# A change to a kernel

A Trainium2 kernel in Tile for eight cores. Each change is traced through the code before it is run; then its result is given, and at the end why.

## The inputs

From the reference program:

~~~python
kernel_name = 'mk_sandwich_d1_jaxref_r4_15874d'
~~~

The reference program's inputs, by name, type and shape, before any split over the cores:

~~~text
L0_attn_x: bfloat16 [4, 512, 1024]
L0_attn_w_qkv: bfloat16 [1536, 1024]
L0_attn_b_qkv: bfloat16 [1536]
L0_attn_w_o: bfloat16 [1024, 1024]
L0_attn_b_o: bfloat16 [1024]
L0_ffn_gate_w: bfloat16 [8, 1024]
L0_ffn_base_w: bfloat16 [1024, 1024]
L0_ffn_base_b: bfloat16 [1024]
L0_ffn_lora_A: bfloat16 [8, 16, 1024]
L0_ffn_lora_B: bfloat16 [8, 1024, 16]
~~~

## The kernel

This version passes the check below.

~~~python
import math
from contextlib import ExitStack
import ml_dtypes
import numpy as np
import concourse.bass as bass
import concourse.tile as tile
from concourse import mybir
from concourse.kernels.custom_comms.operand import DstId, remote_transfer
from concourse.libnrt import (
    PhysicalAddress,
    get_dma_mask_from_physical,
    logical_to_physical_core_id,
)
BF = mybir.dt.bfloat16
F32 = mybir.dt.float32
ACT = mybir.ActivationFunctionType
ALU = mybir.AluOpType
AX = mybir.AxisListType
GROUPS = [list(range(8))]
EPS = 1e-5
def input_shard_spec():
    return {
        "L0_attn_x": (("core_a", "core_b"), None, None),
        "L0_attn_w_o": (("core_a", "core_b", "hbm"), None),
        "L0_ffn_base_w": (("core_a", "core_b", "hbm"), None),
        "L0_ffn_lora_A": (("core_a", "core_b", "hbm"), None, None),
        "L0_ffn_lora_B": (None, ("core_a", "core_b", "hbm"), None),
    }
def _consts():
    p = np.arange(128)
    t = np.arange(512)
    inv = 1.0 / 10000.0 ** (np.arange(0, 32, 2, dtype=np.float32) / 32)
    ang = t[None, :].astype(np.float32) * inv[(p % 32) // 2][:, None]
    cos = np.cos(ang)
    sin = np.sin(ang) * np.where(p % 2 == 0, -1.0, 1.0)[:, None]
    perm = np.zeros((128, 128), np.float32)
    perm[p ^ 1, p] = 1.0
    ident = np.eye(128, dtype=np.float32)
    mask = np.zeros((128, 512), np.float32)
    mask[:, 384:] = np.where(p[None, :] > p[:, None], -1e30, 0.0)
    sel = np.zeros((128, 4, 128), np.float32)
    for j in range(4):
        sel[32 * j, j, :] = -1.0
    blk = (p[:, None] // 32 == np.arange(4)[None, :]).astype(np.float32)
    ones = np.ones((128, 128), np.float32)
    parts = [ident, perm, ones, cos, sin, blk, mask, sel.reshape(128, 512)]
    return np.concatenate(parts, 1).astype(ml_dtypes.bfloat16)
C_ID, C_PERM, C_ONE, C_COS, C_SIN, C_BLK, C_END = np.cumsum(
    [0, 128, 128, 128, 512, 512, 4]
).tolist()
SAFE = 63.0
def kernel(tc, ins, outs):
    nc = tc.nc
    out = outs[0]
    x = ins["L0_attn_x"]
    w_qkv, b_qkv = ins["L0_attn_w_qkv"], ins["L0_attn_b_qkv"]
    w_o, b_o = ins["L0_attn_w_o"], ins["L0_attn_b_o"]
    gate_w = ins["L0_ffn_gate_w"]
    base_w, base_b = ins["L0_ffn_base_w"], ins["L0_ffn_base_b"]
    lora_A, lora_B = ins["L0_ffn_lora_A"], ins["L0_ffn_lora_B"]
    scale = 1.0 / math.sqrt(32.0)
    of = out.rearrange("b s d -> (b s) d")
    ctab = nc.inline_tensor(_consts(), name="ctab")
    hs_sp = nc.sync.partition_id() % 2
    hs_pl = nc.gpsimd.partition_id() % 2
    with (
        tc.sbuf_pool(name="sb", bufs=1) as sb,
        tc.psum_pool(name="ps", bufs=2) as ps,
        nc.allow_low_precision("bf16 intermediates"),
        nc.allow_non_contiguous_dma("small weights"),
        ExitStack() as es,
        ExitStack() as early,
    ):
        ea = early.enter_context(tc.sbuf_pool(name="ea", bufs=1))
        wk = early.enter_context(tc.sbuf_pool(name="wk", bufs=2))
        nc.scalar.preload_act_table_set("natural_log_exp_and_others")
        xs = ea.tile([128, 4, 1024], BF, name="xs")
        ct = sb.tile([128, C_END], BF, name="ct")
        wq = ea.tile([128, 6, 1024], BF, name="wq")
        wor = ea.tile([128, 1024], BF, name="wor")
        wbs = ea.tile([128, 1024], BF, name="wbs")
        las = ea.tile([16, 1024], BF, name="las")
        lbs = ea.tile([128, 8, 16], BF, name="lbs")
        gws = ea.tile([8, 1024], BF, name="gws")
        brq = ea.tile([1, 768], BF, name="brq")
        brow = ea.tile([1, 512], BF, name="brow")
        brows = sb.tile([128, 2, 1024], BF, name="brows")
        xo = sb.tile([128, 2, 1024], BF, name="xo")
        def load_x(t, eng):
            eng.dma_start(out=xs[:, t, :], in_=x[0, t * 128 : (t + 1) * 128, :])
        def load_q(g):
            rows = w_qkv[bass.ds(hs_sp * 512, 512), :]
            nc.sync.dma_start(
                out=wq[:, g, :],
                in_=rows.rearrange("(j g d) i -> g j d i", j=4, g=4)[g],
            )
        epst = sb.tile([128, 1], F32, name="epst")
        warm = ea.tile([128, 512], BF, name="warm")
        nc.gpsimd.memset(warm[:], 1.0)
        nc.gpsimd.memset(epst[:], EPS)
        minus = sb.tile([128, 128], BF, name="minus")
        nc.gpsimd.memset(minus[:], -1.0)
        load_x(0, nc.sync)
        load_x(1, nc.scalar)
        nc.scalar.dma_start(out=ct[:, 0:C_COS], in_=ctab[:, 0:C_COS])
        load_x(2, nc.sync)
        load_x(3, nc.scalar)
        for i in range(2):
            nc.sync.dma_start(
                out=wq[:, 4 + i, :],
                in_=w_qkv[bass.ds(hs_sp * 128 + 1024 + 256 * i, 128), :],
            )
        load_q(0)
        nc.sync.dma_start(out=ct[:, C_COS:], in_=ctab[:, C_COS:C_END])
        for g in range(1, 4):
            load_q(g)
        nc.sync.dma_start(out=wor[:], in_=w_o[:, :])
        nc.sync.dma_start(out=wbs[:], in_=base_w[:, :])
        nc.sync.dma_start(
            out=xo[:],
            in_=x[0, bass.ds(hs_sp * 256, 256), :].rearrange("(t p) d -> p t d", t=2),
        )
        nc.gpsimd.dma_start(
            out=brq[:, 0:512], in_=b_qkv[bass.ds(hs_pl * 512, 512)].unsqueeze(0)
        )
        for i in range(2):
            nc.gpsimd.dma_start(
                out=brq[:, 512 + 128 * i : 640 + 128 * i],
                in_=b_qkv[bass.ds(hs_pl * 128 + 1024 + 256 * i, 128)].unsqueeze(0),
            )
        nc.gpsimd.dma_start(out=las[:], in_=lora_A[0, :, :])
        nc.gpsimd.dma_start(out=gws[:], in_=gate_w[:, :])
        nc.gpsimd.dma_start(out=lbs[:], in_=lora_B[:, :, :].rearrange("e o r -> o e r"))
        for i, b in enumerate((b_o, base_b)):
            nc.gpsimd.dma_start(
                out=brows[:, i, :], in_=b[:].unsqueeze(0).to_broadcast([128, 1024])
            )
        ident = ct[:, C_ID : C_ID + 128]
        pack_o = ea.tile([128, 1024], BF, name="pack_o")
        pack_f = ea.tile([128, 1280], BF, name="pack_f")
        ag_o = sb.tile([128, 8, 1024], BF, name="ag_o")
        ag_f = sb.tile([128, 8, 1280], BF, name="ag_f")
        xa = sb.tile([128, 4, 256], BF, name="xa")
        senders = (1, 2, 4, 5, 3, 6, 7)
        gath = [
            sb.tile([128, 1024], BF, name=f"gath{t}_{r}")
            for t in range(2)
            for r in senders
        ]
        cc = es.enter_context(
            tc.collective(
                replica_groups=GROUPS,
                shared_outs=[ag_o[:], ag_f[:]]
                + [xa[:]]
                + [a[:] for a in gath],
                sems=17,
            )
        )
        s_ago, s_agf = cc.sems[0:2]
        s_xa, s_out = cc.sems[2], cc.sems[3:17]
        def mm(o, l, r, start=True, stop=True):
            nc.tensor.matmul(o, l, r, start=start, stop=stop, skip_group_check=True)
        def rsqrt(var, scl, name):
            rs = wk.tile([128, 2], F32, name="rs_" + name)
            nc.scalar.activation(
                out=rs[:, 0:1], in_=var, func=ACT.Ln, bias=epst[:], scale=scl
            )
            nc.scalar.activation(
                out=rs[:, 1:2], in_=rs[:, 0:1], func=ACT.Exp, scale=-0.5
            )
            return rs[:, 1:2]
        def ln_stats(halves, name):
            st = wk.tile([128, 2, 6], F32, name="st_" + name)
            for i, h in enumerate(halves):
                nc.vector.bn_stats(out=st[:, i, :], in_=h)
            mv = wk.tile([128, 2], F32, name="mv_" + name)
            nc.vector.bn_aggr(out=mv[:], in_=st[:].rearrange("p a b -> p (a b)"))
            return mv[:, 0:1], rsqrt(mv[:, 1:2], 1.0, name)
        kz = [ea.tile([128, 512], BF, name=f"kz{j}") for j in range(4)]
        wos = ea.tile([128, 2, 4, 128], BF, name="wos")
        iota = sb.tile([128, 8], F32, name="iota")
        xT = ea.tile([128, 8, 512], BF, name="xT")
        wqT = [ea.tile([128, 8, 128], BF, name=f"wqT{i}") for i in range(6)]
        vs = ea.tile([128, 4, 4, 33], BF, name="vs")
        bcol = sb.tile([128, 6], F32, name="bcol")
        qk = [ea.tile([128, 512], BF, name=f"qk{g}") for g in range(4)]
        sq = [ea.tile([128, 512], BF, name=f"sq{g}") for g in range(5)]
        cosT, sinT = ct[:, C_COS : C_COS + 512], ct[:, C_SIN : C_SIN + 512]
        def evac(eng, dst, src):
            if eng == "act":
                nc.scalar.copy(out=dst, in_=src)
            else:
                nc.vector.tensor_copy(out=dst, in_=src)
        def turn(src, dst, eng, tag="t"):
            pt = ps.tile(
                [128, 8, 128], BF, name="pt", tag=tag,
                bufs={"t": 2, "big": 3}.get(tag, 1),
            )
            for kt in range(8):
                nc.tensor.transpose(pt[:, kt, :], src(kt), ident)
            evac(eng, dst, pt[:])
        def turn_q(i, eng, tag="t"):
            turn(lambda kt: wq[:, i, kt * 128 : (kt + 1) * 128], wqT[i][:], eng, tag)
        xl, mr = {}, {}
        def stats1(t):
            mr[t] = ln_stats([xs[:, t, 0:512], xs[:, t, 512:1024]], "ln1")
        def half_stats1(t, h):
            if h == 0:
                mr[t] = wk.tile([128, 2, 6], F32, name="st_ln1")
            nc.vector.bn_stats(
                out=mr[t][:, h, :], in_=xs[:, t, h * 512 : (h + 1) * 512]
            )
            if h == 1:
                mv = wk.tile([128, 2], F32, name="mv_ln1")
                nc.vector.bn_aggr(out=mv[:], in_=mr[t][:].rearrange("p a b -> p (a b)"))
                mr[t] = mv[:, 0:1], rsqrt(mv[:, 1:2], 1.0, "ln1")
        def stats1_act(t):
            junk = wk.tile([128, 1024], BF, name="junk", bufs=1)
            acc = wk.tile([128, 3], F32, name="acc")
            nc.scalar.activation(
                out=junk[:], in_=xs[:, t, :], func=ACT.Identity, accum_out=acc[:, 0:1]
            )
            nc.scalar.mul(out=acc[:, 1:2], in_=acc[:, 0:1], mul=-1.0 / 1024)
            yield
            nc.scalar.activation(
                out=junk[:], in_=xs[:, t, :], func=ACT.Square, bias=acc[:, 1:2],
                accum_out=acc[:, 2:3],
            )
            mr[t] = acc[:, 1:2], rsqrt(acc[:, 2:3], 1.0 / 1024, "ln1")
        def norm1(t, negated=False):
            xl[t] = wk.tile([128, 1024], BF, name="xl")
            nc.vector.tensor_scalar(
                out=xl[t][:], in0=xs[:, t, :], scalar1=mr[t][0], scalar2=mr[t][1],
                op0=ALU.add if negated else ALU.subtract, op1=ALU.mult,
            )
        def turn_x(t, eng, tag="t"):
            turn(
                lambda kt: xl[t][:, kt * 128 : (kt + 1) * 128],
                xT[:, :, t * 128 : (t + 1) * 128], eng, tag,
            )
        def proj_mm(pq, g, h, first):
            hs = slice(h * 256, (h + 1) * 256)
            for kt in range(8):
                mm(pq[:, hs], wqT[g][:, kt, :], xT[:, kt, hs], first and kt == 0, kt == 7)
        def rope_in(pq, g, eng):
            qb = wk.tile([128, 512], BF, name="qb", bufs=3)
            if eng == "act":
                nc.scalar.activation(
                    out=qb[:], in_=pq, func=ACT.Identity, bias=bcol[:, g : g + 1]
                )
            else:
                nc.vector.tensor_scalar(
                    out=qb[:], in0=pq, scalar1=bcol[:, g : g + 1], scalar2=None,
                    op0=ALU.add,
                )
            return qb
        def rope_turn(qb):
            pr = ps.tile([128, 512], F32, name="pr", tag="t")
            mm(pr[:], ct[:, C_PERM : C_PERM + 128], qb[:])
            return pr
        def rope_cos(qb, eng):
            t1 = wk.tile([128, 512], BF, name="t1", bufs=3)
            eng.tensor_mul(out=t1[:], in0=qb[:], in1=cosT)
            return t1
        def rope_sin(pr):
            t2 = wk.tile([128, 512], BF, name="t2", bufs=3)
            nc.vector.tensor_mul(out=t2[:], in0=pr[:], in1=sinT)
            return t2
        def rope_sum(g, t1, t2, js=None):
            if g < 4:
                nc.vector.tensor_add(out=qk[g][:], in0=t1[:], in1=t2[:])
                return
            for j in js:
                r = slice(32 * j, 32 * j + 32)
                nc.vector.tensor_add(out=kz[j][r, :], in0=t1[r, :], in1=t2[r, :])
        def square(g, qb, eng=nc.gpsimd):
            eng.tensor_mul(out=sq[g][:], in0=qb[:], in1=qb[:])
        wbc = ea.tile([128, 1024], BF, name="wbc")
        def centre():
            st = wk.tile([128, 2, 6], F32, name="st_b")
            for i in range(2):
                nc.vector.bn_stats(out=st[:, i, :], in_=wbs[:, i * 512 : (i + 1) * 512])
            mv = wk.tile([128, 2], F32, name="mv_b")
            nc.vector.bn_aggr(out=mv[:], in_=st[:].rearrange("p a b -> p (a b)"))
            nc.vector.tensor_scalar(
                out=wbc[:], in0=wbs[:], scalar1=mv[:, 0:1], scalar2=None,
                op0=ALU.subtract,
            )
        def big():
            return ps.tile([128, 512], F32, name="pqb", tag="big", bufs=3)[:]
        with tc.manual_schedule(
            engines={
                mybir.EngineType.PE, mybir.EngineType.Activation,
                mybir.EngineType.DVE, mybir.EngineType.Pool,
            }
        ):
            hs_pe = nc.tensor.partition_id() % 2
            wz = ps.tile([128, 512], F32, name="wz", tag="t")
            for i in range(7):
                mm(wz[:], warm[:, 0:128], warm[:])
            nc.gpsimd.tensor_copy(
                out=brow[:].rearrange("p (g j d) -> p g j d", j=4, g=4),
                in_=brq[:, 0:512].rearrange("p (j g d) -> p g j d", j=4, g=4),
            )
            for j in range(4):
                nc.gpsimd.memset(kz[j][:], 0.0)
            nc.gpsimd.memset(vs[:, :, :, 32], 1.0)
            nc.gpsimd.iota(
                iota[:], pattern=[[1, 8]], base=0, channel_multiplier=0,
                allow_small_or_imprecise_dtypes=True,
            )
            def idle(n):
                wz = ps.tile([128, 512], F32, name="wz", tag="t")
                for i in range(n):
                    mm(wz[:], warm[:, 0:128], warm[:])
            one = stats1_act(1)
            next(one)
            stats1(0)
            next(one, None)
            half_stats1(2, 0)
            norm1(0)
            half_stats1(2, 1)
            turn_x(0, "act")
            half_stats1(3, 0)
            norm1(1, True)
            half_stats1(3, 1)
            norm1(2)
            norm1(3)
            turn_q(4, "dve", "o0")
            turn_x(1, "act")
            turn_x(2, "act", "big")
            turn_q(0, "act", "o1")
            turn_x(3, "dve", "u")
            pb = ps.tile([128, 6], F32, name="pb", tag="t")
            one1 = ct[0:1, C_ONE : C_ONE + 1]
            pqk, pq0 = big(), [big(), big()]
            proj_mm(pqk, 4, 0, True)
            for g in range(4):
                mm(pb[:, g : g + 1], brow[:, g * 128 : (g + 1) * 128], one1)
            for i in range(2):
                mm(pb[:, 4 + i : 5 + i], brq[:, 512 + 128 * i : 640 + 128 * i], one1)
            nc.vector.tensor_copy(out=bcol[:], in_=pb[:])
            proj_mm(pqk, 4, 1, False)
            qbk = rope_in(pqk, 4, "act")
            t1k = rope_cos(qbk, nc.gpsimd)
            half = [slice(h * 256, (h + 1) * 256) for h in range(2)]
            qb0, t1q, t2q = (
                wk.tile([128, 512], BF, name=n, bufs=3) for n in ("qb", "t1", "t2")
            )
            def rope_half(h):
                nc.scalar.activation(
                    out=qb0[:, half[h]], in_=pq0[h][:, half[h]], func=ACT.Identity,
                    bias=bcol[:, 0:1],
                )
                yield
                nc.vector.tensor_mul(
                    out=t1q[:, half[h]], in0=qb0[:, half[h]], in1=cosT[:, half[h]]
                )
                pr = ps.tile([128, 512], F32, name="pr", tag="t")
                mm(pr[:, 0:256], ct[:, C_PERM : C_PERM + 128], qb0[:, half[h]])
                nc.vector.tensor_mul(
                    out=t2q[:, half[h]], in0=pr[:, 0:256], in1=sinT[:, half[h]]
                )
                nc.vector.tensor_add(
                    out=qk[0][:, half[h]], in0=t1q[:, half[h]], in1=t2q[:, half[h]]
                )
            proj_mm(pq0[0], 0, 0, True)
            prk = rope_turn(qbk)
            proj_mm(pq0[1], 0, 1, True)
            t2k = rope_sin(prk)
            ropes = [rope_half(h) for h in range(2)]
            for r in (0, 0, 1):
                next(ropes[r], None)
            turn_q(5, "act", "o0")
            rope_sum(4, t1k, t2k, (0,))
            next(ropes[1], None)
            rope_sum(4, t1k, t2k, (1, 2, 3))
            square(4, qbk)
            square(0, qb0)
            turn_q(1, "act", "o1")
            turn_q(2, "dve", "u")
            turn_q(3, "dve")
            centre()
        def project(g, n):
            pq = ps.tile([128, 512], F32, name="pq", tag="u", bufs=1)
            for kt in range(8):
                mm(pq[:], wqT[g][:, kt, :], xT[:, kt, :], kt == 0, kt == 7)
                if kt % n == n - 1 and kt < 7:
                    yield
            qb = rope_in(pq[:], g, "act")
            yield
            t1 = rope_cos(qb, nc.vector)
            yield
            yield
            rope_sum(g, t1, rope_sin(rope_turn(qb)))
            square(g, qb, nc.vector)
        def packs():
            for a in range(2):
                nc.gpsimd.tensor_copy(
                    out=wos[:, a, :, :].rearrange("p g (j d) -> p g j d", j=4),
                    in_=wor[:, a * 512 : (a + 1) * 512].rearrange(
                        "p (j g d) -> p g j d", j=4, g=4
                    ),
                )
            turn(
                lambda i: wos[:, i // 4, i % 4, :],
                pack_o[:].rearrange("p (a b) -> p a b", a=8), "dve",
            )
            cc.remote_dma_broadcast_einops(
                ag_o[:], pack_o[:], remote_sem=s_ago, repeat="R p f -> S p R f"
            )
            yield
            yield
            turn(
                lambda kt: wbc[:, kt * 128 : (kt + 1) * 128],
                pack_f[:, 0:1024].rearrange("p (a b) -> p a b", a=8), "dve",
            )
            yield
            yield
            pt = ps.tile([128, 8, 128], BF, name="pt", tag="t")
            for kt in range(8):
                nc.tensor.transpose(
                    pt[:, 0, kt * 16 : (kt + 1) * 16],
                    las[:, kt * 128 : (kt + 1) * 128], ident[0:16, 0:16],
                )
                nc.tensor.transpose(
                    pt[:, 2, kt * 8 : (kt + 1) * 8],
                    gws[:, kt * 128 : (kt + 1) * 128], ident[0:8, 0:8],
                )
            nc.tensor.transpose(pt[:, 1, :], lbs[:].rearrange("p e r -> p (e r)"), ident)
            nc.vector.tensor_copy(
                out=pack_f[:, 1024:1280], in_=pt[:, 0:2, :].rearrange("p a b -> p (a b)")
            )
            nc.vector.tensor_copy(
                out=gT[:].rearrange("p a b -> p (a b)"), in_=pt[:, 2, 0:64]
            )
            cc.remote_dma_broadcast_einops(
                ag_f[:], pack_f[:], remote_sem=s_agf, repeat="R p f -> S p R f"
            )
            cc.wait_inc(s_ago, 16, acquire=[ag_o[:]])
            cc.wait_inc(s_agf, 16, acquire=[ag_f[:]])
        gT = sb.tile([128, 8, 8], BF, name="gT")
        nsum = sb.tile([128, 136], F32, name="nsum")
        aT = ea.tile([128, 2, 4, 256], BF, name="aT")
        def row_max(q, mT, mpad, cs):
            m32 = wk.tile([128, 4, 4], F32, name="m32", bufs=1)
            for qt in range(4):
                w = (qt + 1) * 128
                for j in range(4):
                    s = ps.tile([128, 512], F32, name="s", tag="t")
                    mm(s[:, 0:w], q[:, qt * 128 : w], kz[j][:, 0:w])
                    junk = wk.tile([128, 512], BF, name="junk", bufs=1)
                    nc.vector.tensor_tensor_reduce(
                        out=junk[:, 0:w], in0=s[:, 0:w], in1=cs[:, 512 - w : 512],
                        scale=1.0, scalar=-3e38, op0=ALU.add, op1=ALU.max,
                        accum_out=m32[:, qt, j : j + 1],
                    )
            nc.gpsimd.tensor_copy(
                out=mpad[:].rearrange("p q (j r) -> p q j r", j=4)[:, :, :, 0],
                in_=m32[:],
            )
            pm = ps.tile([128, 512], BF, name="pm", tag="t")
            for qt in range(4):
                nc.tensor.transpose(
                    pm[:, qt * 128 : (qt + 1) * 128], mpad[:, qt, :], ident
                )
            nc.vector.tensor_copy(out=mT[:], in_=pm[:])
        def head_groups(kt):
            n = (1, 1, 2, 4)[kt]
            return [tuple(range(j, j + n)) for j in range(0, 4, n)]
        def scores(q, kt, js, mT=None, cs=None):
            q0 = kt * 128
            w = 512 - q0
            n = len(js)
            def heads(t):
                return t[:, 0 : n * w].rearrange("p (j w) -> p j w", j=n)
            p3 = heads(wk.tile([128, 512], BF, name="pT", bufs=8))
            if mT is None:
                s3 = heads(ps.tile([128, 512], F32, name="st", tag="big", bufs=3))
            for i, j in enumerate(js):
                if mT is not None:
                    s1 = ps.tile([128, 512], F32, name="s1", tag="t")
                    mm(s1[:, 0:w], kz[j][:, q0 : q0 + 128], q[:, q0:512], True, False)
                    mm(
                        s1[:, 0:w], cs[:, 512 + 128 * j : 640 + 128 * j],
                        mT[:, q0:512], False, True,
                    )
                    nc.scalar.activation(
                        out=p3[:, i, :], in_=s1[:, 0:w], func=ACT.Exp, scale=scale
                    )
                else:
                    mm(s3[:, i, :], kz[j][:, q0 : q0 + 128], q[:, q0:512])
            if mT is None:
                nc.scalar.activation(out=p3, in_=s3, func=ACT.Exp, scale=scale)
            nc.gpsimd.affine_select(
                out=p3[:, :, 0:128], in_=p3[:, :, 0:128], pattern=[[0, n], [1, 128]],
                compare_op=ALU.is_ge, fill=0.0, base=0, channel_multiplier=-1,
            )
            return p3
        def new_po():
            po = [ps.tile([128, 512], F32, name="po", tag=f"o{h}", bufs=1) for h in range(2)]
            return [t[:, 0:264].rearrange("p (t j e) -> p t j e", t=2, j=4) for t in po]
        def weigh(po, kt, js, pT):
            for i, j in enumerate(js):
                for qt in range(kt, 4):
                    mm(
                        po[qt // 2][:, qt % 2, j, 0:33],
                        pT[:, i, (qt - kt) * 128 : (qt - kt + 1) * 128],
                        vs[:, kt, j, :],
                        kt == 0 and j == 0 and qt % 2 == 0, kt == qt,
                    )
        def normalise(po, h):
            rz = wk.tile([128, 2, 4], F32, name="rz")
            am = wk.tile([128, 2, 4, 32], BF, name="am")
            nc.vector.reciprocal(out=rz[:], in_=po[h][:, :, :, 32])
            nc.vector.tensor_mul(
                out=am[:], in0=po[h][:, :, :, 0:32],
                in1=rz[:].unsqueeze(3).to_broadcast([128, 2, 4, 32]),
            )
            return am
        def flip(dst, am):
            pa = ps.tile([128, 2, 128], BF, name="pa", tag="t")
            for i in range(2):
                nc.tensor.transpose(
                    pa[:, i, :], am[:, i, :, :].rearrange("p j d -> p (j d)"), ident
                )
            nc.vector.tensor_scalar(
                out=dst, in0=pa[:].rearrange("p a b -> p (a b)"),
                scalar1=bcol[:, 5:6], scalar2=None, op0=ALU.add,
            )
        def check_norms():
            pn = ps.tile([128, 5, 4, 4], F32, name="pn", tag="u", bufs=1)
            for g in range(5):
                for t in range(4):
                    mm(
                        pn[:, g, t, :], sq[g][:, t * 128 : (t + 1) * 128],
                        ct[:, C_BLK : C_BLK + 4],
                    )
                yield
            n2 = sb.tile([128, 2], BF, name="n2")
            nc.vector.tensor_reduce(
                out=n2[:, 0:1], in_=pn[:, 0:4, :, :].rearrange("p a b c -> p (a b c)"),
                axis=AX.X, op=ALU.max,
            )
            nc.vector.tensor_reduce(
                out=n2[:, 1:2], in_=pn[:, 4, :, :].rearrange("p b c -> p (b c)"),
                axis=AX.X, op=ALU.max,
            )
            yield
            yield
            yield
            pn2 = ps.tile([1, 2, 128], BF, name="pn2", tag="t")
            for i in range(2):
                nc.tensor.transpose(pn2[:, i, :], n2[:, i : i + 1], ident)
            nm = sb.tile([1, 2], F32, name="nm")
            nc.vector.tensor_reduce(out=nm[:], in_=pn2[:], axis=AX.X, op=ALU.max)
            bound = sb.tile([1, 1], F32, name="bound")
            nc.vector.tensor_mul(out=bound[:], in0=nm[:, 0:1], in1=nm[:, 1:2])
            nc.vector.tensor_scalar(
                out=flag[:], in0=bound[:], scalar1=(SAFE / scale) ** 2, scalar2=None,
                op0=ALU.is_gt,
            )
        flag = sb.tile([1, 1], mybir.dt.int32, name="flag")
        def halves(tag):
            if tag == "o":
                return [
                    ps.tile([128, 512], F32, name="pbo", tag=f"o{n}", bufs=1)[:]
                    for n in range(2)
                ]
            return [
                ps.tile([128, 512], F32, name="pbig", tag="big", bufs=3)[:]
                for n in range(2)
            ]
        def wo_bias(py):
            for n in range(2):
                mm(py[n], ident, brows[:, 0, n * 512 : (n + 1) * 512], True, False)
        def wo_part(py, lhs, half, g, last, ns):
            for n in ns:
                mm(
                    py[n].rearrange("p (r o) -> p r o", r=4), lhs,
                    ag_o[:, 4 * n : 4 * n + 4, bass.ds((half * 4 + g) * 128, 128)],
                    False, last,
                )
        def wo_own(py, t, g):
            wo_part(
                py,
                aT[:, bass.ds(hs_pe, 1), g, t * 128 : (t + 1) * 128].rearrange(
                    "p a b -> p (a b)"
                ),
                hs_pe, g, False, (0, 1),
            )
        def wo_other(py, t, g, n):
            wo_part(py, xa[:, g, t * 128 : (t + 1) * 128], 1 - hs_pe, g, g == 3, (n,))
        steps = [
            (g, kt, js) for g in range(4) for kt in range(4) for js in head_groups(kt)
        ]
        def chain(*gens):
            for g in gens:
                yield from g
                yield
        extra = chain(
            project(1, 2), project(2, 2), packs(), project(3, 2), check_norms()
        )
        with tc.manual_schedule(
            engines={mybir.EngineType.PE, mybir.EngineType.DVE}
        ):
            pTs, pos, flips = {}, {}, []
            def step_scores(i):
                g, kt, js = steps[i]
                return scores(qk[g][:], kt, js)
            ahead, per_g = 2, len(steps) // 4
            lags = {}
            for i in range(len(steps)):
                lags.setdefault(i + max(1, 3 - i % per_g // 2), []).append(i)
            for i in range(ahead):
                pTs[i] = step_scores(i)
            pv = ps.tile([128, 4, 128], F32, name="pv", tag="o0", bufs=1)
            for t in range(4):
                for kt in range(8):
                    mm(
                        pv[:, t, :], xT[:, kt, t * 128 : (t + 1) * 128],
                        wqT[5][:, kt, :], t == 0 and kt == 0, kt == 7,
                    )
            nc.vector.tensor_copy(
                out=vs[:, :, :, 0:32], in_=pv[:].rearrange("p t (j d) -> p t j d", j=4)
            )
            def weigh_step(i):
                g, kt, js = steps[i]
                if g not in pos:
                    pos[g] = new_po()
                weigh(pos[g], kt, js, pTs.pop(i))
                if 3 in js and kt % 2:
                    flips.append((i + 5, aT[:, kt // 2, g, :], normalise(pos[g], kt // 2)))
            for i in range(len(steps)):
                if i + ahead < len(steps):
                    pTs[i + ahead] = step_scores(i + ahead)
                if i == len(steps) - 2:
                    unsafe = nc.values_load(flag[:], min_val=0, max_val=1)
                for s in lags.pop(i, ()):
                    weigh_step(s)
                next(extra, None)
                while flips and flips[0][0] <= i:
                    flip(*flips.pop(0)[1:])
            for _ in extra:
                pass
            assert len(flips) == 1
            flip(*flips.pop()[1:])
            py0 = halves("big")
            wo_bias(py0)
            weigh_step(len(steps) - 1)
            assert not pTs and len(flips) == 1
            early_g = (0, 1, 2)
            wo_own(py0, 0, 0)
            pn = ps.tile([128, 136], F32, name="pn", tag="t")
            def column_sums(kts):
                for kt in kts:
                    mm(pn[:, 128:136], minus[:], gT[:, kt, :], kt == 0, kt == 7)
                    mm(
                        pn[:, 0:128].rearrange("p (e r) -> p e r", e=8), minus[:],
                        ag_f[:, :, 1024 + kt * 16 : 1024 + kt * 16 + 16], False, kt == 7,
                    )
            column_sums(range(2))
            flip(*flips[0][1:])
            column_sums(range(2, 8))
            nc.vector.tensor_copy(out=nsum[:], in_=pn[:])
            wo_own(py0, 0, 1)
            wo_own(py0, 0, 2)
        with tc.If(unsafe > 0):
            cs = ea.tile([128, 1024], BF, name="cs")
            nc.sync.dma_start(out=cs[:], in_=ctab[:, C_END:])
            mT = ea.tile([128, 512], BF, name="mT")
            mpad = ea.tile([128, 4, 128], BF, name="mpad")
            nc.gpsimd.memset(mpad[:], 0.0)
            qg = ea.tile([128, 512], BF, name="qg")
            ag = ea.tile([128, 2, 256], BF, name="ag")
            qa = ea.tile([128, 4, 512], BF, name="qa")
            for g in range(4):
                nc.vector.tensor_copy(out=qa[:, g, :], in_=qk[g][:])
            with tc.For_i(0, 4, 1) as g:
                nc.vector.tensor_copy(
                    out=qg[:], in_=qa[:, bass.ds(g, 1), :].rearrange("p a b -> p (a b)")
                )
                row_max(qg, mT, mpad, cs)
                po = new_po()
                for kt in range(4):
                    for js in head_groups(kt):
                        weigh(po, kt, js, scores(qg, kt, js, mT, cs))
                for h in range(2):
                    flip(ag[:, h, :], normalise(po, h))
                nc.vector.tensor_copy(
                    out=aT[:, :, bass.ds(g, 1), :].rearrange("p h a b -> p h (a b)"),
                    in_=ag[:],
                )
            wo_bias(py0)
            for g in early_g:
                wo_own(py0, 0, g)
        for arm in tc.SwitchCoreId([mybir.EngineType.Pool], n=128):
            rank = arm.logical % 8
            base = arm.logical - rank
            dst = logical_to_physical_core_id(
                base + (rank ^ 1), arm.node_id_4, trn_type="TRN2"
            )
            pa = PhysicalAddress.from_phys(dst)
            free = get_dma_mask_from_physical(arm.pa.phys, dst)
            engines = [e for e in range(16) if free >> e & 1]
            cc.remote_dma_fused(
                [
                    remote_transfer(
                        dst_ids=[DstId(rid=pa.rid, pnc=pa.pnc)],
                        dma_engine_mask=sum(1 << e for e in engines[8 * i : 8 * i + 8]),
                        remote_sem=s_xa.sem,
                        src=aT[:, ~rank & 1, 2 * i : 2 * i + 2, :].rearrange(
                            "p a b -> p (a b)"
                        ),
                        dst=xa[:, 2 * i : 2 * i + 2, :].rearrange("p a b -> p (a b)"),
                    )
                    for i in range(2)
                ]
            )
        cc.wait_inc(s_xa, 16, acquire=[xa[:]])
        def store(ob, t):
            cols = [slice(n * 512, (n + 1) * 512) for n in range(2)]
            for arm in tc.SwitchCoreId(
                [mybir.EngineType.Pool, mybir.EngineType.SP], n=128
            ):
                rank = arm.logical % 8
                phys = [
                    logical_to_physical_core_id(
                        arm.logical - rank + r, arm.node_id_4, trn_type="TRN2"
                    )
                    for r in range(8)
                ]
                masks = [get_dma_mask_from_physical(p, phys[0]) for p in phys]
                if rank:
                    pa = PhysicalAddress.from_phys(phys[0])
                    k = len(senders) * t + senders.index(rank)
                    for n in (1, 0) if rank in (1, 2, 4) else (0, 1):
                        cc.remote_dma_fused(
                            [
                                remote_transfer(
                                    dst_ids=[DstId(rid=pa.rid, pnc=pa.pnc)],
                                    dma_engine_mask=masks[rank],
                                    remote_sem=s_out[k].sem,
                                    src=ob[n][:],
                                    dst=gath[k][:, cols[n]],
                                )
                            ]
                        )
                else:
                    for n in (1, 0):
                        nc.sync.dma_start(
                            out=of[t * 128 : (t + 1) * 128, cols[n]], in_=ob[n][:]
                        )
                    for i, r in enumerate(senders):
                        k = len(senders) * t + i
                        cc.wait_inc(
                            s_out[k], 2 * bin(masks[r]).count("1"), acquire=[gath[k][:]]
                        )
                        row = r * 256 + t * 128
                        nc.sync.dma_start(out=of[row : row + 128, :], in_=gath[k][:])
        pys = [py0, None]
        c = [{}, {}]
        def rstd_of(var, bias, name):
            rs = wk.tile([128, 2], F32, name="rs_" + name)
            nc.scalar.activation(out=rs[:, 0:1], in_=var, func=ACT.Ln, bias=bias)
            nc.scalar.activation(
                out=rs[:, 1:2], in_=rs[:, 0:1], func=ACT.Exp, scale=-0.5
            )
            return rs
        def stats(parts, name):
            st = wk.tile([128, 2, 6], F32, name="st_" + name)
            for i, h in enumerate(parts):
                nc.vector.bn_stats(out=st[:, i, :], in_=h)
            mv = wk.tile([128, 2], F32, name="mv_" + name)
            nc.vector.bn_aggr(out=mv[:], in_=st[:].rearrange("p a b -> p (a b)"))
            return mv
        def stats_y(t):
            c[t]["mv1"] = stats(pys[t], "lny")
            c[t]["rs1"] = rstd_of(c[t]["mv1"][:, 1:2], epst[:], "lny")
        def residual(t, n):
            if n == 0:
                c[t]["x1"] = wk.tile([128, 1024], BF, name="x1")
            ns = slice(n * 512, (n + 1) * 512)
            if t or n:
                yb = wk.tile([128, 512], BF, name="yb")
                nc.scalar.mul(out=yb[:], in_=pys[t][n], mul=c[t]["rs1"][:, 1:2])
                nc.vector.tensor_add(out=c[t]["x1"][:, ns], in0=yb[:], in1=xo[:, t, ns])
            else:
                nc.vector.scalar_tensor_tensor(
                    out=c[t]["x1"][:, ns], in0=pys[t][n], scalar=c[t]["rs1"][:, 1:2],
                    in1=xo[:, t, ns], op0=ALU.mult, op1=ALU.add,
                )
        def shifted(t):
            x1p = c[t]["x1p"] = wk.tile([128, 1024], BF, name="x1p")
            nc.gpsimd.tensor_scalar(
                out=x1p[:], in0=c[t]["x1"][:], scalar1=c[t]["ps1"][:], scalar2=None,
                op0=ALU.add,
            )
        def turn_x1(t, ns=(0, 1)):
            if 0 in ns:
                c[t]["x2T"] = [
                    wk.tile([128, 4, 128], BF, name=f"x2T{n}") for n in range(2)
                ]
            x2T = c[t]["x2T"]
            for n in ns:
                pt = ps.tile([128, 4, 128], BF, name="pt", tag="t")
                for i in range(4):
                    kt = 4 * n + i
                    nc.tensor.transpose(
                        pt[:, i, :], c[t]["x1"][:, kt * 128 : (kt + 1) * 128], ident
                    )
                nc.scalar.copy(out=x2T[n][:], in_=pt[:])
        def x2(t, kt):
            return c[t]["x2T"][kt // 4][:, kt % 4, :]
        def small(shape, dt, name):
            return ps.tile(shape, dt, name=name, tag="t")
        def small_mm(t):
            pl = c[t]["pl"] = small([128, 136], F32, "pl")
            for kt in range(8):
                mm(pl[:, 128:136], x2(t, kt), gT[:, kt, :], kt == 0, kt == 7)
                mm(
                    pl[:, 0:128].rearrange("p (e r) -> p e r", e=8), x2(t, kt),
                    ag_f[:, :, 1024 + kt * 16 : 1024 + kt * 16 + 16], False, kt == 7,
                )
        def stats_x(t):
            x1 = c[t]["x1"]
            mv = c[t]["mv2"] = stats([x1[:, 0:512], x1[:, 512:1024]], "ln2")
            rs = c[t]["rs2"] = rstd_of(mv[:, 1:2], epst[:], "ln2")
            sd = wk.tile([128, 1], F32, name="sd")
            nc.scalar.activation(out=sd[:], in_=rs[:, 0:1], func=ACT.Exp, scale=0.5)
            dg = c[t]["dg"] = wk.tile([128, 128], BF, name="dg")
            nc.scalar.mul(out=dg[:], in_=ident, mul=sd[:])
            e2 = c[t]["e2"] = wk.tile([128, 1], F32, name="e2")
            nc.vector.tensor_scalar(
                out=e2[:], in0=mv[:, 1:2], scalar1=EPS, scalar2=EPS,
                op0=ALU.add, op1=ALU.mult,
            )
            ps1 = c[t]["ps1"] = wk.tile([128, 1], F32, name="ps1")
            nc.vector.tensor_scalar(
                out=ps1[:], in0=c[t]["mv1"][:, 0:1], scalar1=c[t]["rs1"][:, 1:2],
                scalar2=-1.0, op0=ALU.mult, op1=ALU.mult,
            )
        def route(t):
            pc = wk.tile([128, 136], F32, name="pc")
            nc.vector.scalar_tensor_tensor(
                out=pc[:], in0=nsum[:], scalar=c[t]["mv2"][:, 0:1], in1=c[t]["pl"][:],
                op0=ALU.mult, op1=ALU.add,
            )
            lg = pc[:, 128:136]
            mx = wk.tile([128, 8], F32, name="mx")
            nc.vector.max(out=mx[:], in_=lg)
            c[t]["route"] = pc, mx
        def weights(t):
            pc, mx = c[t]["route"]
            lg = pc[:, 128:136]
            gsc = wk.tile([128, 4], F32, name="gsc")
            nc.vector.tensor_sub(out=gsc[:, 0:1], in0=mx[:, 1:2], in1=mx[:, 0:1])
            nc.scalar.activation(
                out=gsc[:, 1:2], in_=gsc[:, 0:1], func=ACT.Exp,
                scale=c[t]["rs2"][:, 1:2],
            )
            ix = wk.tile([128, 8], mybir.dt.uint32, name="ix")
            nc.vector.max_index(out=ix[:], in_max=mx[:], in_values=lg)
            ixf = wk.tile([128, 2], F32, name="ixf")
            nc.vector.tensor_copy(out=ixf[:], in_=ix[:, 0:2])
            c[t]["route"] = pc, gsc, ixf
        def mix(t):
            pc, gsc, ixf = c[t]["route"]
            nc.vector.tensor_scalar(
                out=gsc[:, 2:3], in0=gsc[:, 1:2], scalar1=0.5, scalar2=0.5,
                op0=ALU.mult, op1=ALU.add,
            )
            wf = wk.tile([128, 2, 8], F32, name="wf")
            nc.vector.tensor_scalar(
                out=wf[:, 1, :], in0=iota[:], scalar1=ixf[:, 1:2],
                scalar2=gsc[:, 1:2], op0=ALU.is_equal, op1=ALU.mult,
            )
            nc.vector.reciprocal(out=gsc[:, 3:4], in_=gsc[:, 2:3])
            nc.vector.scalar_tensor_tensor(
                out=wf[:, 0, :], in0=iota[:], scalar=ixf[:, 0:1], in1=wf[:, 1, :],
                op0=ALU.is_equal, op1=ALU.add,
            )
            hs = c[t]["hs"] = wk.tile([128, 8, 16], BF, name="hs")
            nc.vector.scalar_tensor_tensor(
                out=hs[:], in0=pc[:, 0:128].rearrange("p (e r) -> p e r", e=8),
                scalar=gsc[:, 3:4],
                in1=wf[:, 0, :].unsqueeze(2).to_broadcast([128, 8, 16]),
                op0=ALU.mult, op1=ALU.mult,
            )
        def base_mm(t, n, kts=range(8)):
            if "pf" not in c[t]:
                c[t]["pf"] = halves("o") if t else [
                    ps.tile([128, 512], F32, name="pf", tag=tag, bufs=bufs)[:]
                    for tag, bufs in (("big", 3), ("u", 1))
                ]
            pf = c[t]["pf"]
            o3 = pf[n].rearrange("p (r o) -> p r o", r=4)
            for kt in kts:
                mm(
                    o3, x2(t, kt),
                    ag_f[:, 4 * n : 4 * n + 4, kt * 128 : (kt + 1) * 128], kt == 0, False,
                )
        def turn_h(t):
            ph = small([128, 128], BF, "ph")
            nc.tensor.transpose(ph[:], c[t]["hs"][:].rearrange("p e r -> p (e r)"), ident)
            hT = c[t]["hT"] = wk.tile([128, 128], BF, name="hT")
            nc.scalar.copy(out=hT[:], in_=ph[:])
        def bias_mm(t, n):
            mm(
                c[t]["pf"][n], c[t]["dg"][:],
                brows[:, 1, n * 512 : (n + 1) * 512], False, False,
            )
        def lora_mm(t, n):
            mm(
                c[t]["pf"][n].rearrange("p (r o) -> p r o", r=4), c[t]["hT"][:],
                ag_f[:, 4 * n : 4 * n + 4, 1152:1280], False, True,
            )
        def stats_f(t):
            mv = stats(c[t]["pf"], "lnf")
            rs = c[t]["rsf"] = rstd_of(mv[:, 1:2], c[t]["e2"][:], "lnf")
            c[t]["mvf"] = mv
            if t:
                pc1 = c[t]["pc1"] = wk.tile([128, 512], BF, name="pc1")
                nc.vector.tensor_scalar(
                    out=pc1[:], in0=c[t]["pf"][1], scalar1=mv[:, 0:1], scalar2=None,
                    op0=ALU.subtract,
                )
        def last(t):
            pf, x1p, rs, mv = (c[t][i] for i in ("pf", "x1p", "rsf", "mvf"))
            on = wk.tile([128, 2, 512], BF, name="on")
            ob = [wk.tile([128, 512], BF, name=f"ob{n}") for n in range(2)]
            k = wk.tile([128, 1], F32, name="k")
            nc.vector.tensor_scalar(
                out=k[:], in0=mv[:, 0:1], scalar1=rs[:, 1:2], scalar2=-1.0,
                op0=ALU.mult, op1=ALU.mult,
            )
            nc.scalar.activation(
                out=on[:, 0, :], in_=pf[0], func=ACT.Identity,
                scale=rs[:, 1:2], bias=k[:],
            )
            if t:
                nc.vector.scalar_tensor_tensor(
                    out=ob[1][:], in0=c[t]["pc1"][:], scalar=rs[:, 1:2],
                    in1=x1p[:, 512:1024], op0=ALU.mult, op1=ALU.add,
                )
            else:
                nc.vector.scalar_tensor_tensor(
                    out=on[:, 1, :], in0=pf[1], scalar=rs[:, 1:2],
                    in1=x1p[:, 512:1024], op0=ALU.mult, op1=ALU.add,
                )
                nc.vector.tensor_scalar(
                    out=ob[1][:], in0=on[:, 1, :], scalar1=k[:], scalar2=None,
                    op0=ALU.add,
                )
            nc.vector.tensor_add(out=ob[0][:], in0=on[:, 0, :], in1=x1p[:, 0:512])
            return ob
        manual = {
            mybir.EngineType.PE, mybir.EngineType.Activation, mybir.EngineType.DVE,
        }
        with tc.manual_schedule(engines=manual):
            wo_own(py0, 0, 3)
            for n in range(2):
                for g in range(4):
                    wo_other(py0, 0, g, n)
            py1 = pys[1] = halves("o")
            wo_bias(py1)
            for g in range(4):
                wo_own(py1, 1, g)
            for g in range(2):
                wo_other(py1, 1, g, 0)
        early.close()
        wk = late = es.enter_context(
            tc.sbuf_pool(name="late", bufs=2, reuse_waits="tile")
        )
        with tc.manual_schedule(engines=manual):
            stats_y(0)
            residual(0, 0)
            residual(0, 1)
            turn_x1(0, (0,))
            for g in (2, 3):
                wo_other(py1, 1, g, 0)
            turn_x1(0, (1,))
            for g in range(4):
                wo_other(py1, 1, g, 1)
            small_mm(0)
            stats_x(0)
            shifted(0)
            stats_y(1)
            route(0)
            weights(0)
            residual(1, 0)
            mix(0)
            residual(1, 1)
            base_mm(0, 0)
            bias_mm(0, 0)
            base_mm(0, 1, range(2))
            turn_h(0)
            base_mm(0, 1, range(2, 4))
            lora_mm(0, 0)
            turn_x1(1)
            base_mm(0, 1, range(4, 8))
            stats_x(1)
            shifted(1)
            bias_mm(0, 1)
            lora_mm(0, 1)
            small_mm(1)
            stats_f(0)
            base_mm(1, 0)
            route(1)
            ob = last(0)
            weights(1)
            mix(1)
            bias_mm(1, 0)
            base_mm(1, 1, range(6))
            turn_h(1)
            base_mm(1, 1, range(6, 8))
            lora_mm(1, 0)
            bias_mm(1, 1)
            lora_mm(1, 1)
        store(ob, 0)
        with tc.manual_schedule(engines=manual):
            stats_f(1)
            ob = last(1)
        store(ob, 1)
~~~

## The check

Each version is built for the chip and then run in the instruction-level simulator with its race detector on. The run must end, and the outputs must be finite and agree with the reference within bounds. A version can fail by a data race, a semaphore race, a deadlock, NaN or inf, wrong values, a read of memory that it has not written, or a refusal by the build. The simulator fills memory that was never written with NaN and refuses most reads of bytes that still belong to an earlier tile. Tile gives a tile its slot at its first write; tiles of one tag take their slots in the order in which the code first writes them, while other ready work may be reordered; a deadlock over slots is found when the kernel is built.

## Change 1, to the kernel above

~~~diff
--- before.py
+++ after.py
@@ -489,7 +489,8 @@
                         out=p3[:, i, :], in_=s1[:, 0:w], func=ACT.Exp, scale=scale
                     )
                 else:
-                    mm(s3[:, i, :], kz[j][:, q0 : q0 + 128], q[:, q0:512])
+                    rows = slice(32 * j, 32 * j + 32)
+                    mm(s3[:, i, :], kz[j][rows, q0 : q0 + 128], q[rows, q0:512])
             if mT is None:
                 nc.scalar.activation(out=p3, in_=s3, func=ACT.Exp, scale=scale)
             nc.gpsimd.affine_select(
~~~

### Trace

1. One hunk, in `scores`, in the branch `mT is None`. It adds `rows = slice(32 * j, 32 * j + 32)` and narrows the stationary operand `kz[j]` and the moving operand `q` from 128 partitions to 32. The output `s3[:, i, :]`, in a PSUM tile of tag "big" with three buffers, is unchanged. No semaphore, pool tag or tile shape changes. The guarded path through `s1` keeps full contraction.

2. Are the values kept? `nc.gpsimd.memset(kz[j][:], 0.0)` clears each `kz[j]`, and `rope_sum(4, ...)` then writes only `kz[j][r, :]` with `r = slice(32 * j, 32 * j + 32)`. The other 96 rows contribute exact zeros, so the sum over rows 32j to 32j+31 is the same. The values would agree.

3. Is every operand written first and legal? For j=0 the operands are `kz[0][0:32, ...]` and `q[0:32, ...]`; for j=3 they start at partition 96. Both start at the same partition, K is 32, and the output covers 128 partitions. The Trainium skill's page "TensorE: Matmul & The Clock Gate" lists 0, 32, 64 and 96 as row starts, so j=3 is legal by that text. The rows of `kz` come from `rope_sum(4, ...)`, and all rows of `qk[g]` come from `rope_half` for g=0 and from `rope_sum` in `project` for g of 1 to 3. No unwritten bytes are read.

4. What does the narrowing do on the array? Before, every score matmul occupied all four row groups, so consecutive ones could not run beside each other. Now j selects row tile 0, 32, 64 or 96. The same page says matmuls on distinct row groups run concurrently, with starts about 4 ns apart.

5. Which of these share a bank? `head_groups` gives n of 1, 1, 2, 4 for kt of 0 to 3, and each call of `scores` takes one tile `[128, 512]` F32, which is 2048 bytes and exactly one bank.
   - kt=0: w=512, n=1, one head per bank; steps 0 to 3.
   - kt=1: w=384, n=1, one head per bank; steps 4 to 7.
   - kt=2: w=256, n=2; step 8 has heads 0 and 1 at columns 0:256 and 256:512 of one bank, step 9 has heads 2 and 3.
   - kt=3: w=128, n=4; step 10 puts all four heads at columns 0:128 to 384:512 of one bank.

   With n=1 the neighbouring steps write different banks, so distinct row tiles do no harm there.

6. Does anything order the two matmuls of step 8? The loop `for i, j in enumerate(js)` issues head 0 on row tile 0 and head 1 on row tile 32 back to back, with no other PE instruction between. `scores` adds no wait; the only consumer is the ACT `Exp` after the loop. Tile orders these two TensorE instructions, which write one bank of one tile, by queue order only, and that does not cover different row tiles.

7. Do disjoint columns save it? The Trainium skill's page "PSUM — Partial Sum Buffer" states that different row tiles may not access one bank at the same time and that software must keep them apart; a different address in the same bank and quadrant still collides. It reports error 1004 for two row tiles at four or more columns per matmul. Here each matmul writes 256 columns in all four quadrants. That pages' remark that matmuls complete in program order does not separate them, since their streaming overlaps.

8. Could the start flags hurt instead? Each `mm` defaults to start and stop, clearing the bank's written bits. Nothing accumulates afterward onto these columns, so the data of head 0 stays. No value fault comes from the flags.

9. Slots and deadlock: the tag order of "big" is unchanged, and `pTs` is indexed as before. The ACT read of `s3` still depends on all its matmuls. No wait loses its increment.

10. Weighing: the arithmetic, the operands and the slots hold. The fault is at step 8 of g=0, where row tiles 0 and 32 write one PSUM bank with nothing ordering them; step 10 repeats it with four row tiles, and g of 1 to 3 repeat both. The forecast is a reported bank conflict between unordered accesses. A build refusal over the start at partition 96 is a smaller possibility, and a pass would need the checker to let the row tiles through.

Verdict before the run: it fails with a data race (chance of passing: 17 in 100).

### Result

The version failed with a data race.

~~~text
concourse.bass_interp.WorkerRaceCondition: Worker process crashed during simulation: 1 (exit code 1), 2 (exit code 1), 3 (exit code 1), 4 (exit code 1), 5 (exit code 1), 6 (exit code 1), 7 (exit code 1), 8 (exit code 1)
Worker 1 raised bass_rust.PsumBankConflict: PSUM bank conflict (core 0): PE WRITE(st_552) and the earlier PE WRITE(st_552) both use PSUM bank 3, partitions 0-31, and nothing orders them: the earlier instruction is PE instruction #392 and engine PE is only synchronized with PE instructions through #344. PSUM collision: two Tensor Engine matmuls from different row tiles (stationary operands at SBUF partitions 0 and 32, tiling mode 32x128) write the same PSUM bank quadrant (partitions 0-127 and 0-127) without ordering. The PE array runs different row tiles of one tiling mode concurrently; on trn2 [cut]
Prior Instruction I-553 :  PE Matmult wait:S[Activation_88]>=26 out=[dt.float32@st_552_set:[[512, 128], [1, 256]]] in=[dt.bfloat16@qk0_189_set+256:[[512, 32], [1, 256]], dt.bfloat16@kz0_174_set+256:[[512, 32], [1, 128]]] start_tensor_calc=True stop_tensor_calc=True tile_size=(32, 128) tile_position=(0, 0) ldweights=False  layer=timed_kernel
Current Instruction I-554 :  PE Matmult out=[dt.float32@st_552_set+256:[[512, 128], [1, 256]]] in=[dt.bfloat16@qk0_189_set+16640:[[512, 32], [1, 256]], dt.bfloat16@kz1_175_set+16640:[[512, 32], [1, 128]]] start_tensor_calc=True stop_tensor_calc=True tile_size=(32, 128) tile_position=(32, 0) ldweights=False  update:S[PE_88]+=9 layer=timed_kernel
Prior Instruction Traceback:
File "kernel.py", line 637, in kernel
pTs[i + ahead] = step_scores(i + ahead)
File "kernel.py", line 611, in step_scores
return scores(qk[g][:], kt, js)
File "kernel.py", line 493, in scores
mm(s3[:, i, :], kz[j][rows, q0 : q0 + 128], q[rows, q0:512])
~~~

## Trying a fix

Steps 6 and 7 found it: I-553 and I-554 are step 8's heads 0 and 1 (g=0, kt=2), row tiles at partitions 0 and 32, sharing `st_552` in bank 3. Each narrowed head needs its own PSUM tile, at kt=3 too. The message is cut after "on trn2".

~~~diff
--- before.py
+++ after.py
@@ -476,6 +476,4 @@
                 return t[:, 0 : n * w].rearrange("p (j w) -> p j w", j=n)
             p3 = heads(wk.tile([128, 512], BF, name="pT", bufs=8))
-            if mT is None:
-                s3 = heads(ps.tile([128, 512], F32, name="st", tag="big", bufs=3))
             for i, j in enumerate(js):
                 if mT is not None:
@@ -491,7 +489,9 @@
                 else:
                     rows = slice(32 * j, 32 * j + 32)
-                    mm(s3[:, i, :], kz[j][rows, q0 : q0 + 128], q[rows, q0:512])
-            if mT is None:
-                nc.scalar.activation(out=p3, in_=s3, func=ACT.Exp, scale=scale)
+                    st = ps.tile([128, 512], F32, name="st", tag="big", bufs=3)
+                    mm(st[:, 0:w], kz[j][rows, q0 : q0 + 128], q[rows, q0:512])
+                    nc.scalar.activation(
+                        out=p3[:, i, :], in_=st[:, 0:w], func=ACT.Exp, scale=scale
+                    )
             nc.gpsimd.affine_select(
                 out=p3[:, :, 0:128], in_=p3[:, :, 0:128], pattern=[[0, n], [1, 128]],
~~~

Live tiles never share a bank, and a reused slot waits for the `Exp` that read it, so row tiles in one bank become ordered. Each g now takes 16 "big" tiles instead of 11 over the same three buffers. At kt=3 the fourth head waits for the first head's `Exp`, whose `pT` slot was freed by a `weigh` issued earlier, so a slot deadlock is unlikely. PSUM space and values stay unchanged. Chance of passing: 88 in 100.

The patched version passed the check.

The pass confirms that one PSUM tile per head removes the conflict, for the four heads of `kt` = 3 too; the patched version was not run on a chip. It cures the fault and keeps every head narrowed. It gives up the shared `Exp` of the two- and four-head tiles, now 16 instead of 11 per g, and with three "big" buffers four heads of `kt` = 3 cannot be in flight together. No other place needs mending.

## Why change 1 failed

The PSUM page gives the rule: different row tiles may not write one bank quadrant at once, and software must order them. Before the change, all 128 rows used every row group, so there was a single row tile, and the zeros in `kz[j]` kept the heads apart. A chip would be harmed too: the page reports error 1004 for such a pair at four or more columns per matmul.

The trace in hindsight. The forecast was right. Steps 5 to 7 decided it, and they hold.

The failing result closes the doubt left in step 10 about the checker letting row tiles through. The other doubt there, a refusal of the start at partition 96, is closed by the patched version, which keeps that start for j=3 and passed. The conflict forecast for the four heads of score step 10 was not reached in the failing run. The trace's weighing also leaves out score step 9, whose heads 2 and 3 share a bank on row tiles 64 and 96 in the same way; the patched version separates these as well.

To carry over. When a matmul's contraction is narrowed to a slice of rows that selects a different row tile of one tiling mode from one matmul to the next, check whether two such matmuls write the same PSUM bank quadrant with no wait or explicit drain that orders them: different row tiles of one tiling mode run concurrently, and queue order on the engine does not separate them, even at disjoint columns.
